# Embedding lookup, split-precision attention and top-2 mixture-of-experts layer

A Trainium2 kernel in raw Bass, and a series of changes to it. Each change is traced through the code, then its result is given.

The kernel gathers embedding rows by indirect DMA, then runs attention, normalisation and routing over 8 batches of 512 tokens, and last runs 72 expert tiles of 128 rows. The middle phase is a software pipeline: in one step `nxt`, `prv`, `nm` and `rt` are batches at lags 0, 2, 3 and 4, and the step is cut into three groups `g` of eight slots `k`. TensorE computes scores, projections and ranks into `ps`, ScalarE does exponentials, copies and normalisation, VectorE does maxima, statistics and routing, GpSimd splits operands and scatters expert lists, and the sync queue moves rows. Each engine runs its own instruction stream, and semaphores counted per batch or per group order them; `route` rises by `R` = 23 for every routed batch. The expert phase starts from the plan that `make_plan` writes in scratch cut from `xT`.

## The inputs

The reference program's inputs, by name, type and shape:

~~~text
x: int32 [8, 512]
fside_BS_values: float32 [8, 512]
L0_tok_word_emb: float32 [25426, 192]
L0_tok_tok_type_emb: float32 [2, 192]
L0_tok_pos_emb: float32 [512, 192]
L0_tok_promoter_k: float32 [25426, 64]
L0_tok_promoter_W: float32 [64, 192]
L0_tok_promoter_b: float32 [192]
L0_tok_co_exp_k: float32 [25426, 64]
L0_tok_co_exp_W: float32 [64, 192]
L0_tok_co_exp_b: float32 [192]
L0_tok_gene_family_k: float32 [25426, 64]
L0_tok_gene_family_W: float32 [64, 192]
L0_tok_gene_family_b: float32 [192]
L0_tok_peca_grn_k: float32 [25426, 64]
L0_tok_peca_grn_W: float32 [64, 192]
L0_tok_peca_grn_b: float32 [192]
L0_tok_cat_fc_W: float32 [961, 192]
L0_tok_cat_fc_b: float32 [192]
L0_tok_cat_ln_g: float32 [192]
L0_tok_cat_ln_b: float32 [192]
L0_tok_cat_proj_W: float32 [192, 192]
L0_tok_cat_proj_b: float32 [192]
L0_tok_ln_g: float32 [192]
L0_tok_ln_b: float32 [192]
L0_tok_homologous_index: int32 [25426]
L0_attn_qkv_weight: float32 [576, 192]
L0_attn_qkv_bias: float32 [576]
L0_attn_proj_weight: float32 [192, 192]
L0_attn_proj_bias: float32 [192]
L0_ffn_ln_gamma: float32 [192]
L0_ffn_ln_beta: float32 [192]
L0_ffn_router_w: float32 [192, 8]
L0_ffn_w1: float32 [8, 192, 768]
L0_ffn_w2: float32 [8, 768, 192]
~~~

## The kernel

This version passes the check below. Parts that the changes do not touch are left out, as marked.

~~~python
from contextlib import ExitStack
import concourse.bass as bass
from concourse import mybir
F32 = mybir.dt.float32
BF16 = mybir.dt.bfloat16
I32 = mybir.dt.int32
ALU = mybir.AluOpType
ACT = mybir.ActivationFunctionType
AX = mybir.AxisListType
ds = bass.ds
P = 128
NB, S = 8, 512
TPB = S // P
NT = NB * TPB
H = 192
HC = H // 2
DK, NTAB = 64, 4
NH, HD = 12, 16
HG = 4
NG = NH // HG
E, FF = 8, 768
FC = FF // P
FH = FF // 2
CAP = NB * S
DU = 8
DT = 2 * NB * S // P + E
QP = 6
QPARTS = (0, 0, 1, 0, 2, 1)
KPARTS = (0, 1, 0, 2, 0, 1)
QROWS = QP * HD
NEG = 2
ROUTING = 2600
ALPHA = 0.35
SCALE = HD ** -0.5
FUSED = ((64, 0, 1), (0, 1, 2), (64, 2, 2), (0, 3, 3))
C_ID, C_TRI, C_ONE, C_LOW, C_CAP, C_F, C_I, C_PAD, C_TOK = 0, 128, 256, 384, 448, 456, 528, 600, 601
C_PADTOK = C_TOK + NT
C_END = C_PADTOK + 1
def after(eng, sem, n):
    if not isinstance(n, int) or n > 0:
        eng.wait_ge(sem, n)
def pipeline(eng, count, unroll, lag, step, peel=1):
# ... lines 43 to 50 left out
def build_program(nc, a, out_ext):
    ctx = ExitStack()
    with ctx:
        def sb(name, shape, dt=F32):
            return ctx.enter_context(nc.sbuf_tensor(name, shape, dt))
        def sem(name):
            return ctx.enter_context(nc.semaphore(name))
        qkd = nc.dram_tensor("qk_parts", [2, 3, P, 3, S], BF16, kind="Internal").ap()
        lists = nc.dram_tensor("expert_lists", [E * CAP + P, 2], F32, kind="Internal").ap()
        xrows = nc.dram_tensor("expert_input_rows", [NB * S + P, H], F32, kind="Internal").ap()
# ... lines 61 to 80 left out
        KS = part(2 * NH * S // 2).bitcast(BF16).rearrange("p (b h s) -> p b h s", b=2, h=NH)
        QS = part(2 * NH * S // 2).bitcast(BF16).rearrange("p (b h s) -> p b h s", b=2, h=NH)
        PT = part(2 * HG * S).rearrange("p (b h s) -> p b h s", b=2, h=HG)
        VV = part(2 * TPB * NH * 32).rearrange("p (b t h d) -> p b t h d", b=2, t=TPB, h=NH)
        xs = part(2 * 2 * S).rearrange("p (b k s) -> p b k s", b=2, k=2)
        at = NH * S
        G = part(4 * 512).rearrange("p (b n) -> p b n", b=4)
        GT = part(2 * 512).rearrange("p (b n) -> p b n", b=2)
# ... lines 89 to 105 left out
        OT = sb("OT", [P, 2, NG, S])
# ... lines 107 to 121 left out
        ps = ctx.enter_context(nc.psum_tensor("ps", [P, 8, 512], F32))
# ... lines 123 to 142 left out
        def gate(e):
            e.nop(nofuse=True)
# ... lines 145 to 160 left out
            def step(i, k):
                t = tile_of(i, k, 0)
                i, k, s = t
                after(e, g_hid[k], 16 * i)
                gate(e)
                after(e, g_we[k], 16 * i)
                gate(e)
                e.dma_start(ids[:, k:k + 1], a["ids"][ds(s, 1)].rearrange("t p c -> (t p) c")).then_inc(g_id[k], 16)
                if isinstance(i, int) and i == 0 and k == 0:
                    e.wait_ge(s_zero, 1)
                after(e, t1_done, s - 3)
                gate(e)
                e.dma_start(G[:, k, 449:450], a["vals"][ds(s, 1)].rearrange("t p c -> (t p) c")).then_inc(g_val[k], 16)
# ... lines 174 to 185 left out
            def step(i, k):
                t = tile_of(i, k, 0)
                if t is not None:
                    ti, tk, s = t
                    e.wait_ge(g_id[tk], 16 * (ti + 1))
                    after(e, g_tab[tk], 16 * ti)
                    gate(e)
                    e.indirect_dma_start(out=hid[:, tk:tk + 1], out_offset=None, in_=a["homo"],
                                         in_offset=bass.IndirectOffsetOnAxis(ap=ids[:, tk:tk + 1], axis=0)).then_inc(g_hid[tk], 16)
                    after(e, t1_done, s - 3)
                    gate(e)
                    e.indirect_dma_start(out=G[:, tk, 0:H], out_offset=None, in_=a["word"],
                                         in_offset=bass.IndirectOffsetOnAxis(ap=ids[:, tk:tk + 1], axis=0)).then_inc(g_we[tk], 16)
                t = tile_of(i, k, 1)
                if t is not None:
                    ti, tk, s = t
                    e.wait_ge(g_hid[tk], 16 * (ti + 1))
                    gate(e)
                    e.indirect_dma_start(out=G[:, tk, H:H + NTAB * DK], out_offset=None, in_=a["tabs"],
                                         in_offset=bass.IndirectOffsetOnAxis(ap=hid[:, tk:tk + 1], axis=0)).then_inc(g_tab[tk], 16)
            pipeline(e, NB, 4, 1, step, 3)
        def a_pe(e):
# ... lines 208 to 220 left out
            def step(i, k):
# ... lines 222 to 237 left out
                if t := tile_of(i, k, 1):
# ... lines 239 to 241 left out
                    for c in range(4):
                        K = P if c < 3 else 66
# ... lines 244 to 408 left out
        def smoothing(e):
# ... lines 410 to 414 left out
            e.wait_ge(cs_dve, 3)
            e.scalar_tensor_tensor(z, lg, ALPHA, lw, ALU.mult, ALU.add).then_inc(cs_dve, 1)
            e.wait_ge(cs_act, 3)
            e.tensor_scalar(p2.bitcast(I32), v.bitcast(I32), 0x7F800000, None, ALU.bitwise_and).then_inc(cs_dve, 1)
            e.wait_ge(cs_dve, 5)
            e.tensor_tensor(d1, v, p2, ALU.subtract).then_inc(cs_dve, 1)
            e.scalar_tensor_tensor(d2, p2, 2.0, v, ALU.mult, ALU.subtract).then_inc(cs_dve, 1)
            e.wait_ge(cs_dve, 7)
            e.tensor_tensor(up, d1, d2, ALU.is_gt).then_inc(cs_dve, 1)
            e.wait_ge(cs_dve, 8)
            e.scalar_tensor_tensor(cs, up, 1.0, p2, ALU.add, ALU.mult).then_inc(cs_dve, 1)
            e.wait_ge(cs_dve, 9)
            e.reciprocal(ics, cs).then_inc(cs_dve, 1)
            for kt in range(2):
                e.tensor_scalar(wqkv[0:HC, kt, :], wqkv[0:HC, kt, :], cs[:, kt:kt + 1], None, ALU.mult).then_inc(w_scaled, 1)
            e.wait_ge(cs_dve, 10)
        def smoothing_act(e):
# ... lines 432 to 435 left out
            e.wait_ge(cs_dve, 4)
            e.activation(v, z, ACT.Exp).then_inc(cs_act, 1)
        s_id0 = sem("zero_fill_done")
        ics = csm[:, 11, :]
        room = xT[:, :, :, :].rearrange("p b k n -> p (b k n)")
        at = 0
        def room_part(n):
            nonlocal at
            at += n
            assert at <= NB * 2 * S
            return room[:, at - n:at]
# ... lines 447 to 476 left out
        R = 23
        R_DIF, R_SEL, R_SLOT = 2, 14, 17
        at = 3 * 2 * S
        cnt, ntl, start, stop_, shift = (room_part(E) for _ in range(5))
        nti = room_part(E).bitcast(I32)
        idx = room_part(DT)
        tef = room_part(DT)
        lt_, in_ = room_part(DT), room_part(DT)
        idi = room_part(DT).bitcast(I32)
        tei = room_part(DT).bitcast(I32)
        idr = room_part(DU).bitcast(I32)
        toki = room_part(DU).bitcast(I32)
        eg = room_part(DU * 2).rearrange("p (b n) -> p b n", b=DU)
        XG = parts[:, :, :, :].rearrange("p b j s -> p (b j s)").bitcast(F32).rearrange("p (b n) -> p b n", b=DU)
# ... lines 491 to 493 left out
        Y = sums[:, 0:2 * H].rearrange("p (b n) -> p b n", b=2)
# ... lines 495 to 510 left out
        SB = 3
        S1, S2, PVB, MISC = 0, SB, 6, 7
        NS = TPB * HG
# ... lines 514 to 524 left out
        op_done = [sem(f"out_proj_done{k}") for k in range(2)]
        def batch_of(i, kb, lag):
            i, kb = i + (kb - lag) // 2, (kb - lag) % 2
            if isinstance(i, int) and not 0 <= 2 * i + kb < NB:
                return None
            return i, kb, 2 * i + kb
# ... lines 531 to 537 left out
        def qk_job(e, i, kb, b, m, free):
# ... lines 539 to 541 left out
            e.matmul(ps[:, MISC, :], wqkv[0:HC + 1, 1, P * m:P * m + P], xs[0:HC + 1, kb, 1, :],
                     start=False, stop=True).then_inc(qk_done, 1)
        def v_job(e, i, kb, b, jj, free):
            free()
            for t in range(2):
# ... lines 547 to 553 left out
        def b_pe(e):
# ... lines 555 to 557 left out
            def p1(n, m, x):
                kb, g, h, qt = m // 3, m % 3, x // TPB, x % TPB
                after(e, max_done, NS * n + x + 1 - SB)
                e.matmul(ps[:, S1 + (NS * m + x) % SB, :], QS[0:QROWS, kb, HG * g + h, P * qt:P * qt + P],
                         KS[0:QROWS, kb, HG * g + h, :], start=True, stop=True).then_inc(p1_done, 1)
            def p2(n, m, x):
                kb, kt, h = m // 3, x // HG, HG * (m % 3) + x % HG
                after(e, exp_done, NS * n + x + 1 - SB)
                e.matmul(ps[:, S2 + (NS * m + x) % SB, :], KS[0:QROWS + NEG, kb, h, P * kt:P * kt + P],
                         QS[0:QROWS + NEG, kb, h, :], start=True, stop=True).then_inc(p2_done, 1)
            def pv(n, m, kt):
                kb, g = m // 3, m % 3
# ... lines 570 to 575 left out
                mm.then_inc(pv_done, 1)
            def turn(rt, hf):
                _, p, b = rt
                e.wait_ge(xff_ready, 2 * b + hf + 1)
                for t in range(2):
                    for kt in range(2):
# ... lines 582 to 590 left out
            def ranks(rt):
                _, p, b = rt
                one = const[:, C_ONE:C_ONE + P]
                e.wait_ge(route, R * b + R_SEL)
                e.matmul(ps[:, MISC, 0:TPB * E], const[:, C_TRI:C_TRI + P],
                         sel[:, p, :, :].rearrange("p t n -> p (t n)"), start=True, stop=False)
                for t in range(1, TPB):
                    e.matmul(ps[:, MISC, E * t:TPB * E], one,
                             sel[:, p, 0:TPB - t, :].rearrange("p t n -> p (t n)"), start=False, stop=False)
                e.matmul(ps[:, MISC, 0:TPB * E], one, cum[:, p, :].unsqueeze(1).broadcast_to((P, TPB, E)),
                         start=False, stop=True).then_inc(rank_done, 1)
            def step(i, kb):
                b = 2 * i + kb - 1
                nxt, att, prv = (batch_of(i, kb, lag) for lag in range(3))
                rt = batch_of(i, kb, 4)
                had = lambda lag: upto(b + 1 - lag, NB)
                pending = [(qk_copied, 6 * had(0)), (v_ready, 2 * had(0)), (nmt_ready, upto(3 * b - 1, NB * NG)),
# ... lines 608 to 612 left out
                def free():
                    for which, n in pending:
                        after(e, which, n)
                def job(which, n):
                    pending[:] = [(which, n)]
                for g in range(3):
# ... lines 619 to 625 left out
                    for k in range(8):
# ... lines 627 to 652 left out
                            if g == 0 and k in (4, 5, 6):
                                qk_job(e, *nxt, k - 4, free)
                                job(qk_copied, 6 * nxt[2] + 2 * (k - 3))
                            if g == 2 and k in (3, 4):
                                v_job(e, *nxt, k - 3, free)
                                job(v_ready, 2 * nxt[2] + k - 2)
                        if rt and g == 0 and k == 7:
                            free()
                            logits(rt)
                            job(route, R * rt[2] + R_DIF)
                        if rt and g == 2 and k == 0:
                            free()
                            ranks(rt)
                            job(route, R * rt[2] + R_SLOT)
                        if prv and g == 2 and k in (5, 7):
                            jj = (k - 5) // 2
                            pi, pk, pb = prv
                            e.wait_ge(ot_ready, 3 * pb + 3)
                            free()
                            for t in range(2):
                                sl = slice(P * (2 * jj + t), P * (2 * jj + t) + P)
                                for gg in range(NG):
                                    mm = e.matmul(ps[:, MISC, H * t:H * t + H], OT[:, pk, gg, sl], wo[:, gg, :],
                                                  start=gg == 0, stop=gg == NG - 1)
                            mm.then_inc(op_done[pk], 1)
                            job(h2_ready, 2 * pb + jj + 1)
            b_steps(e, step)
            e.wait_ge(route, R * NB)
            e.matmul(ps[:, PVB, 0:E], const[:, C_ONE:C_ONE + P], cum[:, NB % 2, :], start=True, stop=True).then_inc(cnt_done, 1)
        def qk_evac(e, m, i, kb):
            x = 6 * i + 3 * kb + m
            p = (3 * kb + m) % 2
            e.wait_ge(qk_done, x + 1)
            after(e, parts_ready, x - 1)
            e.activation(qk32[:, p, :], ps[:, MISC, :], ACT.Copy).then_inc(qk_copied, 1)
            if isinstance(x, int):
                if x >= 2:
                    e.wait_ge(stored[(m - 2) % 3], 16 * ((x - 2) // 3 + 1))
            else:
                e.wait_ge(stored[(m - 2) % 3], 16 * (2 * i + kb + (m - 2) // 3 + 1))
            e.activation(parts[:, p, 0, :], ps[:, MISC, :], ACT.Copy).then_inc(qk_copied, 1)
        def v_evac(e, jj, kb, x, used):
            e.wait_ge(v_done, x + 1)
            after(e, pv_done, used)
            e.activation(VV[:, kb, 2 * jj:2 * jj + 2, :, 0:HD],
                         ps[:, MISC, 0:2 * H].rearrange("p (t h d) -> p t h d", t=2, h=NH), ACT.Copy).then_inc(v_ready, 1)
        def b_act(e):
            smoothing_act(e)
            def norm(n, b):
                e.wait_ge(mv4_ready[n], TPB * b + TPB)
                e.activation(lv4[:, n, :], mv4[:, n, :, 1], ACT.Ln, bias=eps[:, 0:1]).then_inc(log4[n], 1)
                e.wait_ge(log4[n], b + 1)
                e.activation(rs4[:, n, :], lv4[:, n, :], ACT.Exp, scale=-0.5).then_inc(rs4_ready[n], 1)
            def route_act(g, k, i, kb, nm, rt):
                if rt and g == 0 and k in (1, 3):
                    hf = k // 2
                    e.wait_ge(xt4_done, 2 * rt[2] + hf + 1)
                    after(e, lg_done, rt[2])
                    e.activation(xfT[0:HC, 2 * hf:2 * hf + 2, :, :],
                                 ps[0:HC, MISC, :].rearrange("p (t k n) -> p t k n", t=2, k=2), ACT.Copy).then_inc(xt4_ready, 1)
                if nm and g == 0 and k == 7:
                    norm(0, nm[2])
                if rt and g == 1 and k == 1:
                    e.wait_ge(route, R * rt[2] + R_DIF)
                    e.activation(probs[:, :, :], dif[:, :, :], ACT.Exp).then_inc(rexp, 1)
                if nm and g == 1 and k in (4, 5):
                    b = nm[2]
                    e.wait_ge(aff_ready[0], 2 * b + 2)
                    after(e, xhat_ready, TPB * b)
                    gate(e)
                    for t in range(2 * (k - 4), 2 * (k - 4) + 2):
                        e.activation(hs[:, t, :], hall[:, ds(TPB * b + t, 1), :].rearrange("p a n -> p (a n)"),
                                     ACT.Identity, bias=nmr[:, 0, t:t + 1], scale=rs4[:, 0, t:t + 1]).then_inc(hs_ready, 1)
                if nm and g == 1 and k in (6, 7):
                    b = nm[2]
                    e.wait_ge(hs_ready, TPB * b + TPB)
                    gate(e)
                    for t in range(2 * (k - 6), 2 * (k - 6) + 2):
                        x = hall[:, ds(TPB * b + t, 1), :].rearrange("p a n -> p (a n)")
                        e.activation(x, x, ACT.Identity, bias=nmr[:, 0, t:t + 1], scale=rp1[:, t:t + 1]).then_inc(res_ready, 1)
                if nm and g == 2 and k == 1:
                    norm(1, nm[2])
                if nm and g == 2 and k in (6, 7):
                    ni, p, b = nm
                    e.wait_ge(aff_ready[1], b + 1)
                    after(e, x_out[p], 16 * ni)
                    after(e, xt4_done, 2 * (b - 1))
                    for t in range(2 * (k - 6), 2 * (k - 6) + 2):
                        e.activation(xf[:, p, t, :], hs[:, t, :], ACT.Identity, bias=nmr[:, 1, t:t + 1],
                                     scale=rs4[:, 1, t:t + 1]).then_inc(xhat_ready, 1)
            def step(i, kb):
                nxt, nm, rt = batch_of(i, kb, 0), batch_of(i, kb, 3), batch_of(i, kb, 4)
                for g in range(3):
                    neg, old, last = (group_of(i, 3 * kb + g, lag) for lag in (4, 5, 6))
                    for k in range(8):
                        if old:
                            n, m = old[2], old[1]
                            for x in (2 * k, 2 * k + 1):
# ... lines 751 to 754 left out
                                e.activation(PT[:, kt % 2, h, :], ps[:, S2 + (NS * m + x) % SB, :],
                                             ACT.Exp, scale=SCALE).then_inc(exp_done, 1)
                        if k == 1 and last:
                            e.wait_ge(pv_done, 4 * last[2] + 4)
# ... lines 759 to 765 left out
                        if k == 3 and last:
# ... lines 767 to 770 left out
                            e.wait_ge(sum_log, last[2] + 1)
                            e.activation(rsum[:, :], sums[:, :], ACT.Exp, scale=-1.0).then_inc(rsum_ready, 1)
                        if k == 3 and neg:
                            e.wait_ge(nmt_ready, neg[2] + 1)
# ... lines 775 to 785 left out
        def split(e, i, kb, m):
            x = 6 * i + 3 * kb + m
            p = (3 * kb + m) % 2
            e.wait_ge(qk_copied, 2 * x + 2)
            after(e, parts_ready, x)
            e.tensor_tensor(rest[:, :], qk32[:, p, :], parts[:, p, 0, :], ALU.subtract).then_inc(rest_done, 1)
            e.wait_ge(rest_done, x + 1)
            gate(e)
            e.tensor_copy(parts[:, p, 1, :], rest[:, :]).then_inc(mid_done, 1)
            e.wait_ge(mid_done, x + 1)
            e.tensor_tensor(parts[:, p, 2, :], rest[:, :], parts[:, p, 1, :], ALU.subtract).then_inc(parts_ready, 1)
        def b_pool(e):
# ... lines 798 to 802 left out
            e.wait_ge(b_fill, 3)
            e.memset(zero, 0.0).then_inc(c_zero, 1)
            e.wait_ge(c_zero, 1)
            e.memset(pad_entry[:, 0:1], 0.0).then_inc(c_zero, 1)
            e.wait_ge(c_zero, 2)
            e.tensor_copy(pad_entry[:, 1:2], const[:, C_PADTOK:C_PADTOK + 1]).then_inc(c_zero, 1)
            def gamma_beta(p, b, hf):
                x = xf[:, p, 2 * hf:2 * hf + 2, :]
                c = c5[:, :, :]
                e.wait_ge(xhat_ready, TPB * b + 2 * hf + 2)
                after(e, xff_ready, 2 * b + hf)
                e.tensor_tensor(c, x, lnp[:, 4, :].unsqueeze(1).broadcast_to((P, 2, H)), ALU.mult).then_inc(c5_done, 1)
                e.wait_ge(c5_done, 2 * b + hf + 1)
                e.tensor_tensor(x, c, lnp[:, 5, :].unsqueeze(1).broadcast_to((P, 2, H)), ALU.add).then_inc(xff_ready, 1)
            def before_it(b):
                e.wait_ge(route, R * b + 7)
                low = const[:, C_LOW:C_LOW + E * E].unsqueeze(1).broadcast_to((P, TPB, E * E))
                eqt = equal.rearrange("p (t e) -> p t e", t=TPB)
                e.tensor_tensor(eqt, eqt, low, ALU.mult).then_inc(route, 1)
                e.wait_ge(route, R * b + 8)
                e.tensor_tensor(above, above, equal, ALU.add).then_inc(route, 1)
            def step(i, kb):
                nxt, rt = batch_of(i, kb, 0), batch_of(i, kb, 4)
                if rt:
                    gamma_beta(rt[1], rt[2], 0)
                    gamma_beta(rt[1], rt[2], 1)
                if nxt and not (isinstance(i, int) and nxt[2] == 0):
                    for m in range(3):
                        split(e, nxt[0], nxt[1], m)
                if rt:
                    before_it(rt[2])
                    e.wait_ge(slots_ready, rt[2] + 1)
                    gate(e)
                    if isinstance(i, int) and rt[2] == 0:
                        e.wait_ge(c_pad, 64)
                    for t in range(TPB):
                        for x in range(2):
                            e.indirect_dma_start(out=lists, out_offset=bass.IndirectOffsetOnAxis(ap=slots[:, rt[1], t, x:x + 1], axis=0),
                                                 in_=entry[:, rt[1], t, x, :], in_offset=None).then_inc(scat[rt[1]], 16)
            b_steps(e, step)
        def b_sync(e):
# ... lines 844 to 867 left out
            def step(i, kb):
                nxt, nm, rt = batch_of(i, kb, 0), batch_of(i, kb, 3), batch_of(i, kb, 4)
                if rt:
                    b = rt[2]
                    e.wait_ge(xff_ready, 2 * b + 2)
                    e.dma_start(xrows[ds(S * b, S), :].rearrange("(t p) c -> p t c", p=P), xf[:, rt[1], :, :]).then_inc(x_out[rt[1]], 16)
                if nxt:
                    stacks(nxt[0], nxt[1])
                if nm:
                    b = nm[2]
                    e.wait_ge(res_ready, TPB * b + TPB)
                    e.dma_start(out_ext[ds(S * b, S), :].rearrange("(t p) c -> p t c", p=P),
                                hall[:, ds(TPB * b, TPB), :]).then_inc(res_out, 16)
            b_steps(e, step)
        def b_dve(e):
            e.wait_ge(b_fill, 3)
            e.memset(cum[:, 0, :], 0.0).then_inc(c_fill, 1)
            e.wait_ge(c_fill, 1)
            def spread(x):
                return x.unsqueeze(2).broadcast_to((P, TPB, E))
            def sums4(n, b, hf):
                for t in (2 * hf, 2 * hf + 1):
                    if n == 0:
                        gate(e)
                        e.bn_stats(st4[:, 0, t, :], hall[:, ds(TPB * b + t, 1), :].rearrange("p a n -> p (a n)")).then_inc(bn4[0], 1)
                    else:
                        e.wait_ge(hs_ready, TPB * b + TPB)
                        gate(e)
                        e.bn_stats(st4[:, 1, t, :], hs[:, t, :]).then_inc(bn4[1], 1)
            def mean_var4(n, b):
                e.wait_ge(bn4[n], TPB * b + TPB)
                after(e, rs4_ready[n], b)
                gate(e)
                for t in range(TPB):
                    e.bn_aggr(mv4[:, n, t, :], st4[:, n, t, :]).then_inc(mv4_ready[n], 1)
            def offsets(n, b):
                e.wait_ge(mv4_ready[n], TPB * b + TPB)
                e.wait_ge(rs4_ready[n], b + 1)
                after(e, (res_ready, xhat_ready)[n], TPB * b)
                if n == 0:
                    e.tensor_scalar(rp1, rs4[:, 0, :], 1.0, None, ALU.add).then_inc(aff_ready[0], 1)
                e.scalar_tensor_tensor(nmr[:, n, :], mv4[:, n, :, 0], -1.0, rs4[:, n, :], ALU.mult, ALU.mult).then_inc(aff_ready[n], 1)
            def choose(part, i, p, b):
                n = (0, 2, 5, 9)[part]
                def did(ins):
                    nonlocal n
                    n += 1
                    ins.then_inc(route, 1)
                def have(k):
                    e.wait_ge(route, R * b + k)
                if part == 0:
                    lg = ps[:, MISC, 0:TPB * E].rearrange("p (t n) -> p t n", t=TPB)
# ... lines 920 to 924 left out
                if part == 1:
                    e.wait_ge(rexp, b + 1)
                    did(e.tensor_reduce(sm, probs, AX.X, ALU.add))
                    have(3)
                    did(e.reciprocal(rs, sm))
                    have(4)
                    did(e.tensor_tensor(probs, probs, spread(rs), ALU.mult))
                    return
                ab = above.rearrange("p (t e f) -> p t e f", t=TPB, e=E)
                if part == 2:
                    q4 = probs.unsqueeze(2).broadcast_to((P, TPB, E, E))
                    p4 = probs.unsqueeze(3).broadcast_to((P, TPB, E, E))
                    eq = equal.rearrange("p (t e f) -> p t e f", t=TPB, e=E)
                    have(5)
                    did(e.tensor_tensor(eq, q4, p4, ALU.is_equal))
                    did(e.tensor_tensor(ab, q4, p4, ALU.is_gt))
                    return
                have(9)
                did(e.tensor_reduce(rk, ab, AX.X, ALU.add))
                have(10)
                did(e.tensor_scalar(sel[:, p, :, :], rk, 2.0, None, ALU.is_lt))
                did(e.tensor_scalar(first, rk, 0.0, None, ALU.is_equal))
                have(11)
# ... lines 948 to 952 left out
                assert n == 15
            def place(part, i, p, b):
                n = 15 if part == 0 else R
                def did(ins):
                    nonlocal n
                    n += 1
                    ins.then_inc(route, 1)
                def have(k):
                    e.wait_ge(route, R * b + k)
                if part == 0:
                    have(15)
                    did(e.tensor_tensor(tmp, first, probs, ALU.mult))
                    e.wait_ge(rank_done, b + 1)
                    did(e.tensor_tensor(slot, ps[:, MISC, 0:TPB * E].rearrange("p (t n) -> p t n", t=TPB),
                                        const[:, C_CAP:C_CAP + E].unsqueeze(1).broadcast_to((P, TPB, E)), ALU.add))
                    did(e.tensor_tensor(tmp2, second, probs, ALU.mult))
                    have(16)
                    did(e.tensor_reduce(pa, tmp, AX.X, ALU.add))
                    have(18)
                    did(e.tensor_reduce(pb_, tmp2, AX.X, ALU.add))
                    did(e.tensor_tensor(first, first, slot, ALU.mult))
                    have(20)
                    did(e.tensor_tensor(dn, pa, pb_, ALU.add))
                    did(e.tensor_tensor(second, second, slot, ALU.mult))
                    assert n == R
                    return
                have(22)
                e.reciprocal(rd, dn).then_inc(slot_sum, 1)
                e.tensor_reduce(sa, first, AX.X, ALU.add).then_inc(slot_sum, 1)
                have(R)
                e.tensor_reduce(sb_, second, AX.X, ALU.add).then_inc(slot_sum, 1)
                e.wait_ge(slot_sum, 3 * b + 3)
                after(e, scat[p], 128 * i)
                for x, pr_ in enumerate((pa, pb_)):
                    e.tensor_tensor(entry[:, p, :, x, 0], pr_, rd, ALU.mult).then_inc(gates_in, 1)
                    e.tensor_copy(entry[:, p, :, x, 1], const[:, ds(C_TOK + TPB * b, TPB)]).then_inc(gates_in, 1)
                e.tensor_copy(slots[:, p, :, 0], sa).then_inc(gates_in, 1)
                e.wait_ge(gates_in, 5 * b + 5)
                e.tensor_copy(slots[:, p, :, 1], sb_).then_inc(slots_ready, 1)
            def route_dve(g, k, nm, rt):
                if rt:
                    if (g, k) in ((1, 0), (1, 1), (1, 3), (1, 5)):
                        choose((k + 1) // 2, *rt)
                    if g == 2 and k in (1, 3):
                        place(k // 2, *rt)
                if nm:
                    b = nm[2]
                    if g == 0 and k in (3, 5):
                        e.wait_ge(h2_ready, 2 * b + k // 4 + 1)
                        sums4(0, b, k // 4)
                    if g == 0 and k == 6:
                        mean_var4(0, b)
                    if g == 1 and k == 1:
                        offsets(0, b)
                    if g == 1 and k in (6, 7):
                        sums4(1, b, k - 6)
                    if g == 2 and k == 0:
                        mean_var4(1, b)
                    if g == 2 and k == 5:
                        offsets(1, b)
            def x_in(i, kb, b, kt):
                if kt == 0:
                    after(e, qk_done, 3 * (b - 1))
                    after(e, v_done, 2 * (b - 1))
                e.tensor_scalar(xs[0:HC, kb, kt, :], xT[0:HC, ds(b, 1), kt, :].rearrange("p a n -> p (a n)"),
                                ics[:, kt:kt + 1], None, ALU.mult).then_inc(xs_ready, 1)
            def step(i, kb):
                nxt, prv, nm, rt = (batch_of(i, kb, lag) for lag in (0, 2, 3, 4))
# ... lines 1021 to 1026 left out
                for g in range(3):
                    cur, neg, last = (group_of(i, 3 * kb + g, lag) for lag in (3, 4, 6))
                    for k in range(8):
                        if cur:
# ... lines 1031 to 1033 left out
                            for uu in range(2):
                                x = NS * n + 2 * k + uu
                                e.wait_ge(p1_done, x + 1)
                                e.tensor_reduce(nmx[:, m % 2, 2 * (k % 2) + uu, k // 2:k // 2 + 1], ps[:, S1 + (NS * m + 2 * k + uu) % SB, :],
                                                AX.X, ALU.max, negate=True).then_inc(max_done, 1)
                        if k == 0 and neg:
                            n, m = neg[2], neg[1]
                            e.wait_ge(max_done, NS * n + NS)
                            e.tensor_copy(npt[:, m % 2, :, 0:HG], nmx[:, m % 2, :, :]).then_inc(nh_done, 1)
                            e.wait_ge(nh_done, n + 1)
                            e.tensor_tensor(npt[:, m % 2, :, HG:2 * HG], nmx[:, m % 2, :, :], npt[:, m % 2, :, 0:HG],
                                            ALU.subtract).then_inc(np_ready, 1)
                        route_dve(g, k, nm, rt)
                        if nxt and g == 0 and k in (1, 2):
                            x_in(*nxt, k - 1)
                        if k == 2 and last:
                            n = last[2]
                            e.wait_ge(pvs_ready, n + 1)
                            gate(e)
                            e.stream_shuffle(sums[:, :], pvs[:, :], [HD] * 32).then_inc(shf_done, 1)
                        if k == 4 and last:
                            n, m = last[2], last[1]
                            lk, lg = m // 3, m % 3
                            e.wait_ge(rsum_ready, n + 1)
                            after(e, op_done[lk], 2 * last[0])
                            e.tensor_tensor(OT[:, lk, lg, :], pvs[:, :], rsum[:, :], ALU.mult).then_inc(ot_ready, 1)
                        if prv and g == 2 and k in (6, 7):
                            jj = k - 6
                            e.wait_ge(op_done[prv[1]], 2 * prv[0] + jj + 1)
                            hh = hall[:, ds(4 * prv[2] + 2 * jj, 2), :].rearrange("p a n -> p (a n)")
                            e.tensor_tensor(hh, ps[:, MISC, 0:2 * H], hh, ALU.add).then_inc(h2_ready, 1)
            b_steps(e, step)
        def c_begin(e):
            e.wait_ge(h2_ready, 2 * NB)
        def c_sync(e):
            c_begin(e)
            for x in range(E):
                e.dma_start(w1[0:HC, x, :, :], a["w1"][:, x, :, :]).then_inc(s_w, 16)
                e.dma_start(w2[:, x, :, :], a["w2"][:, x, :, :]).then_inc(s_w, 16)
        def make_plan(e):
            n = 0
            def did(ins):
                nonlocal n
                n += 1
                ins.then_inc(plan, 1)
                e.wait_ge(plan, n)
            e.wait_ge(cnt_done, 1)
            did(e.tensor_copy(cnt, ps[:, PVB, 0:E]))
# ... lines 1082 to 1087 left out
            did(e.tensor_tensor(pair, ntl.unsqueeze(1).broadcast_to((P, E, E)),
                                const[:, C_LOW:C_LOW + E * E].rearrange("p (e f) -> p e f", e=E), ALU.mult))
            did(e.tensor_reduce(start, pair, AX.X, ALU.add))
            did(e.tensor_tensor(stop_, start, cnt, ALU.add))
            did(e.tensor_tensor(shift, const[:, C_CAP:C_CAP + E], start, ALU.subtract))
            did(e.tensor_scalar(shift, shift, const[:, C_PAD:C_PAD + 1], None, ALU.subtract))
            f, tile_row = const[:, C_F:C_F + DT], const[:, C_I:C_I + DT]
            did(e.tensor_scalar(idx, f, 0.0, const[:, C_PAD:C_PAD + 1], ALU.mult, ALU.add))
            did(e.tensor_scalar(tef, tile_row, start[:, 1:2], None, ALU.is_ge))
            for x in range(E):
                did(e.tensor_scalar(lt_, f, stop_[:, x:x + 1], None, ALU.is_lt))
                did(e.scalar_tensor_tensor(in_, f, start[:, x:x + 1], lt_, ALU.is_ge, ALU.mult))
                did(e.scalar_tensor_tensor(lt_, f, shift[:, x:x + 1], in_, ALU.add, ALU.mult))
                did(e.tensor_tensor(idx, idx, lt_, ALU.add))
                if x >= 2:
                    did(e.scalar_tensor_tensor(tef, tile_row, start[:, x:x + 1], tef, ALU.is_ge, ALU.add))
            did(e.tensor_copy(tei, tef))
            e.tensor_copy(idi, idx).then_inc(plan_ready, 1)
        idr_ready, tok_ready = sem("tile_entries_chosen"), sem("gate_and_tokens_kept")
        egath = [sem(f"entries_in{k}") for k in range(2)]
        gath = [sem(f"x_rows_in{k}") for k in range(DU)]
        xd_done, xd_ready, hd_done, silu_done = sem("x_turned"), sem("x_turned_ready"), sem("inner_done"), sem("silu_done")
        w1_ready = [sem(f"expert_w1_chosen{k}") for k in range(2)]
        y_done, y_ready = sem("y_done"), sem("y_ready")
# ... lines 1112 to 1122 left out
        def d_pe(e):
            e.wait_ge(s_w, 2 * E * 16)
            e.wait_ge(plan_ready, 1)
            def step(i, k):
                if t := dtile(i, k, 3):
                    ti, tk, s = t
                    e.wait_ge(xd_ready, s + 1)
                    e.wait_ge(w1_ready[0], s + 1)
                    e.wait_ge(w1_ready[1], s + 1)
                    for hf in range(2):
                        after(e, silu_done, 2 * (s - 2) + hf + 1)
                        for c in range(3):
                            f0 = FH * hf + P * c
                            for kt in range(2):
                                m = e.matmul(ps[:, 1 + 2 * (tk % 2) + hf, P * c:P * c + P], w1s[0:HC, tk % 2, kt, f0:f0 + P],
                                             xgT[0:HC, tk % 2, kt, :], start=kt == 0, stop=kt == 1)
                        m.then_inc(hd_done, 1)
                if t := dtile(i, k, 2):
                    ti, tk, s = t
                    e.wait_ge(gath[tk], 16 * (ti + 1))
                    after(e, xd_ready, s)
                    for kt in range(2):
                        m = e.transpose(ps[0:HC, 0, P * kt:P * kt + P], XG[:, tk, HC * kt:HC * kt + HC], ident)
                    m.then_inc(xd_done, 1)
                if t := dtile(i, k, 4):
                    ti, tk, s = t
                    ex_ = e.value_load(tei[0:1, ds(s, 1)], min_val=0, max_val=E - 1)
                    after(e, y_ready, s - 1)
                    for c in range(FC):
                        if c % 3 == 0:
                            e.wait_ge(silu_done, 2 * s + c // 3 + 1)
                        m = e.matmul(ps[:, 6 + tk % 2, 0:H], hT[:, tk % 2, c, :], w2[:, ds(ex_, 1), c, :].rearrange("p a n -> p (a n)"),
                                     start=c == 0, stop=c == FC - 1)
                    m.then_inc(y_done, 1)
            pipeline(e, DT // DU, DU, 4, step)
        def d_act(e):
            def step(i, k):
                if t := dtile(i, k, 3):
                    ti, tk, s = t
                    for hf in range(2):
                        e.wait_ge(hd_done, 2 * s + hf + 1)
                        after(e, y_done, s - 1)
                        e.activation(hT[:, tk % 2, 3 * hf:3 * hf + 3, :],
                                     ps[:, 1 + 2 * (tk % 2) + hf, 0:FH].rearrange("p (c n) -> p c n", c=3), ACT.Silu).then_inc(silu_done, 1)
                        if hf == 0 and (t2 := dtile(i, k, 2)):
                            dst, src = choose_w1(e, 1, t2[1], t2[2])
                            e.activation(dst, src, ACT.Copy).then_inc(w1_ready[1], 1)
                elif t2 := dtile(i, k, 2):
                    dst, src = choose_w1(e, 1, t2[1], t2[2])
                    e.activation(dst, src, ACT.Copy).then_inc(w1_ready[1], 1)
                if t := dtile(i, k, 2):
                    ti, tk, s = t
                    e.wait_ge(xd_done, s + 1)
                    after(e, hd_done, 2 * (s - 2) + 2)
                    e.activation(xgT[0:HC, tk % 2, :, :], ps[0:HC, 0, 0:2 * P].rearrange("p (k n) -> p k n", k=2),
                                 ACT.Copy).then_inc(xd_ready, 1)
# ... lines 1179 to 1188 left out
            def step(i, k):
                if t := dtile(i, k, 0):
                    ti, tk, s = t
                    after(e, y_ready, s - DU + 1)
                    e.tensor_copy(idr[:, tk:tk + 1], idi[:, ds(s, 1)]).then_inc(idr_ready, 1)
                if t := dtile(i, k, 1):
                    ti, tk, s = t
                    e.wait_ge(egath[tk % 2], 16 * (DU // 2 * ti + tk // 2 + 1))
                    after(e, added, 16 * (s - DU + 1))
                    e.tensor_copy(toki[:, tk:tk + 1], eg[:, tk, 1:2]).then_inc(tok_ready, 1)
                if t := dtile(i, k, 2):
                    dst, src = choose_w1(e, 0, t[1], t[2])
                    e.tensor_copy(dst, src).then_inc(w1_ready[0], 1)
                if t := dtile(i, k, 4):
                    ti, tk, s = t
                    e.wait_ge(y_done, s + 1)
                    after(e, added, 16 * (s - 1))
                    e.tensor_scalar(Y[:, tk % 2, :], ps[:, 6 + tk % 2, 0:H], eg[:, tk, 0:1], None, ALU.mult).then_inc(y_ready, 1)
            pipeline(e, DT // DU, DU, 4, step)
        def d_pool(e):
# ... lines 1209 to 1214 left out
            def step(i, k):
                if t := dtile(i, k, 0):
                    ti, tk, s = t
                    e.wait_ge(idr_ready, s + 1)
                    gate(e)
                    after(e, y_ready, s - DU + 1)
                    gate(e)
                    e.indirect_dma_start(out=eg[:, tk, :], out_offset=None, in_=lists,
                                         in_offset=bass.IndirectOffsetOnAxis(ap=idr[:, tk:tk + 1], axis=0)).then_inc(egath[tk % 2], 16)
                if t := dtile(i, k, 1):
                    ti, tk, s = t
                    e.wait_ge(tok_ready, s + 1)
                    gate(e)
                    after(e, xd_done, s - DU + 1)
                    gate(e)
                    e.indirect_dma_start(out=XG[:, tk, :], out_offset=None, in_=xrows,
                                         in_offset=bass.IndirectOffsetOnAxis(ap=toki[:, tk:tk + 1], axis=0)).then_inc(gath[tk], 16)
                if t := dtile(i, k, 5):
                    ti, tk, s = t
                    e.wait_ge(y_ready, s + 1)
                    gate(e)
                    after(e, added, 16 * s)
                    gate(e)
                    e.indirect_dma_start(out=out_ext, out_offset=bass.IndirectOffsetOnAxis(ap=toki[:, tk:tk + 1], axis=0),
                                         in_=Y[:, tk % 2, :], in_offset=None, compute_op=ALU.add).then_inc(added, 16)
            pipeline(e, DT // DU, DU, 5, step)
            e.wait_ge(added, 16 * DT)
        block = ctx.enter_context(nc.Block())
        @block.sync
# ... lines 1244 to 1268 left out
def host_arrays(I):
    import numpy as np
    A = {k: np.asarray(v) for k, v in I.items()}
# ... lines 1272 to 1300 left out
    k[:, C_ID:C_ID + P] = np.eye(P)
    k[:, C_TRI:C_TRI + P] = np.triu(np.ones((P, P)), 1)
    k[:, C_ONE:C_ONE + P] = 1
    k[:, C_LOW:C_LOW + E * E] = np.tril(np.ones((E, E)), -1).reshape(1, -1)
    k[:, C_CAP:C_CAP + E] = CAP * np.arange(E)
    k[:, C_F:C_F + DT] = P * np.arange(DT)[None] + np.arange(P)[:, None]
    k[:, C_I:C_I + DT] = P * np.arange(DT)
    k[:, C_PAD] = E * CAP + np.arange(P)
    k[:, C_TOK:C_TOK + NT] = P * np.arange(NT)[None] + np.arange(P)[:, None]
    k[:, C_PADTOK] = NB * S + np.arange(P)
    r["const"] = k
    return r
def kernel(**inputs):
# ... lines 1314 to 1318 left out
    aps = {n[3:]: nc.dram_tensor(n, v.shape, mybir.dt.from_np(v.dtype), kind="ExternalInput").ap() for n, v in arrays.items()}
    out = nc.dram_tensor("out_0", [NB * S + P, H], F32, kind="ExternalOutput").ap()
# ... lines 1321 to 1324 left out
~~~

## The check

Each version is built for the chip and then run in the instruction-level simulator with its race detector on. The run must end, and the outputs must be finite and agree with the reference within bounds. A version can fail by a data race (a PSUM bank conflict among them), a semaphore race, a deadlock, NaN or inf, wrong values, a read of memory that it has not written, or a refusal by the build. The simulator fills memory that was never written with NaN and refuses most reads of bytes that still belong to an earlier tile.

## Change 1, to the kernel above

~~~diff
--- before.py
+++ after.py
@@ -33,7 +33,7 @@
 ALPHA = 0.35
 SCALE = HD ** -0.5
 FUSED = ((64, 0, 1), (0, 1, 2), (64, 2, 2), (0, 3, 3))
-C_ID, C_TRI, C_ONE, C_LOW, C_CAP, C_F, C_I, C_PAD, C_TOK = 0, 128, 256, 384, 448, 456, 528, 600, 601
+C_ID, C_TRI, C_ONE, C_LOW, C_CAP, C_F, C_PAD, C_TOK = 0, 128, 256, 384, 448, 456, 528, 529
 C_PADTOK = C_TOK + NT
 C_END = C_PADTOK + 1
 def after(eng, sem, n):
@@ -481,7 +481,7 @@
         nti = room_part(E).bitcast(I32)
         idx = room_part(DT)
         tef = room_part(DT)
-        lt_, in_ = room_part(DT), room_part(DT)
+        behind, within, number = (room_part(DT * E).rearrange("p (t n) -> p t n", t=DT) for _ in range(3))
         idi = room_part(DT).bitcast(I32)
         tei = room_part(DT).bitcast(I32)
         idr = room_part(DU).bitcast(I32)
@@ -712,17 +712,17 @@
                                  ps[0:HC, MISC, :].rearrange("p (t k n) -> p t k n", t=2, k=2), ACT.Copy).then_inc(xt4_ready, 1)
                 if nm and g == 0 and k == 7:
                     norm(0, nm[2])
+                if nm and g == 1 and k in (0, 1):
+                    b = nm[2]
+                    e.wait_ge(aff_ready[0], 2 * b + 2)
+                    after(e, xhat_ready, TPB * b)
+                    gate(e)
+                    for t in range(2 * k, 2 * k + 2):
+                        e.activation(hs[:, t, :], hall[:, ds(TPB * b + t, 1), :].rearrange("p a n -> p (a n)"),
+                                     ACT.Identity, bias=nmr[:, 0, t:t + 1], scale=rs4[:, 0, t:t + 1]).then_inc(hs_ready, 1)
                 if rt and g == 1 and k == 1:
                     e.wait_ge(route, R * rt[2] + R_DIF)
                     e.activation(probs[:, :, :], dif[:, :, :], ACT.Exp).then_inc(rexp, 1)
-                if nm and g == 1 and k in (4, 5):
-                    b = nm[2]
-                    e.wait_ge(aff_ready[0], 2 * b + 2)
-                    after(e, xhat_ready, TPB * b)
-                    gate(e)
-                    for t in range(2 * (k - 4), 2 * (k - 4) + 2):
-                        e.activation(hs[:, t, :], hall[:, ds(TPB * b + t, 1), :].rearrange("p a n -> p (a n)"),
-                                     ACT.Identity, bias=nmr[:, 0, t:t + 1], scale=rs4[:, 0, t:t + 1]).then_inc(hs_ready, 1)
                 if nm and g == 1 and k in (6, 7):
                     b = nm[2]
                     e.wait_ge(hs_ready, TPB * b + TPB)
@@ -822,15 +822,16 @@
                 e.wait_ge(route, R * b + 8)
                 e.tensor_tensor(above, above, equal, ALU.add).then_inc(route, 1)
             def step(i, kb):
-                nxt, rt = batch_of(i, kb, 0), batch_of(i, kb, 4)
-                if rt:
-                    gamma_beta(rt[1], rt[2], 0)
-                    gamma_beta(rt[1], rt[2], 1)
+                nxt, nm, rt = batch_of(i, kb, 0), batch_of(i, kb, 3), batch_of(i, kb, 4)
                 if nxt and not (isinstance(i, int) and nxt[2] == 0):
                     for m in range(3):
                         split(e, nxt[0], nxt[1], m)
                 if rt:
                     before_it(rt[2])
+                if nm:
+                    gamma_beta(nm[1], nm[2], 0)
+                    gamma_beta(nm[1], nm[2], 1)
+                if rt:
                     e.wait_ge(slots_ready, rt[2] + 1)
                     gate(e)
                     if isinstance(i, int) and rt[2] == 0:
@@ -990,8 +991,10 @@
                 e.wait_ge(gates_in, 5 * b + 5)
                 e.tensor_copy(slots[:, p, :, 1], sb_).then_inc(slots_ready, 1)
             def route_dve(g, k, nm, rt):
+                if nm and g == 1 and k == 0:
+                    offsets(0, nm[2])
                 if rt:
-                    if (g, k) in ((1, 0), (1, 1), (1, 3), (1, 5)):
+                    if (g, k) in ((1, 0), (1, 2), (1, 3), (1, 5)):
                         choose((k + 1) // 2, *rt)
                     if g == 2 and k in (1, 3):
                         place(k // 2, *rt)
@@ -1091,18 +1094,24 @@
             did(e.tensor_tensor(stop_, start, cnt, ALU.add))
             did(e.tensor_tensor(shift, const[:, C_CAP:C_CAP + E], start, ALU.subtract))
             did(e.tensor_scalar(shift, shift, const[:, C_PAD:C_PAD + 1], None, ALU.subtract))
-            f, tile_row = const[:, C_F:C_F + DT], const[:, C_I:C_I + DT]
-            did(e.tensor_scalar(idx, f, 0.0, const[:, C_PAD:C_PAD + 1], ALU.mult, ALU.add))
-            did(e.tensor_scalar(tef, tile_row, start[:, 1:2], None, ALU.is_ge))
-            for x in range(E):
-                did(e.tensor_scalar(lt_, f, stop_[:, x:x + 1], None, ALU.is_lt))
-                did(e.scalar_tensor_tensor(in_, f, start[:, x:x + 1], lt_, ALU.is_ge, ALU.mult))
-                did(e.scalar_tensor_tensor(lt_, f, shift[:, x:x + 1], in_, ALU.add, ALU.mult))
-                did(e.tensor_tensor(idx, idx, lt_, ALU.add))
-                if x >= 2:
-                    did(e.scalar_tensor_tensor(tef, tile_row, start[:, x:x + 1], tef, ALU.is_ge, ALU.add))
-            did(e.tensor_copy(tei, tef))
-            e.tensor_copy(idi, idx).then_inc(plan_ready, 1)
+            f = const[:, C_F:C_F + DT].unsqueeze(2).broadcast_to((P, DT, E))
+            def per_expert(x):
+                return x.unsqueeze(1).broadcast_to((P, DT, E))
+            e.tensor_tensor(behind, f, per_expert(start), ALU.is_ge).then_inc(plan, 1)
+            e.tensor_tensor(within, f, per_expert(stop_), ALU.is_lt).then_inc(plan, 1)
+            e.tensor_tensor(number, f, per_expert(shift), ALU.add).then_inc(plan, 1)
+            n += 3
+            e.wait_ge(plan, n)
+            e.tensor_tensor(within, within, behind, ALU.mult).then_inc(plan, 1)
+            e.tensor_reduce(tef, behind, AX.X, ALU.add).then_inc(plan, 1)
+            n += 2
+            e.wait_ge(plan, n)
+            did(e.tensor_tensor(number, number, within, ALU.mult))
+            e.tensor_scalar(tei, tef, -1.0, None, ALU.add).then_inc(plan, 1)
+            e.tensor_reduce(idx, number, AX.X, ALU.add).then_inc(plan, 1)
+            n += 2
+            e.wait_ge(plan, n)
+            e.tensor_scalar(idi, idx, const[:, C_PAD:C_PAD + 1], None, ALU.add).then_inc(plan_ready, 1)
         idr_ready, tok_ready = sem("tile_entries_chosen"), sem("gate_and_tokens_kept")
         egath = [sem(f"entries_in{k}") for k in range(2)]
         gath = [sem(f"x_rows_in{k}") for k in range(DU)]
@@ -1304,7 +1313,6 @@
     k[:, C_LOW:C_LOW + E * E] = np.tril(np.ones((E, E)), -1).reshape(1, -1)
     k[:, C_CAP:C_CAP + E] = CAP * np.arange(E)
     k[:, C_F:C_F + DT] = P * np.arange(DT)[None] + np.arange(P)[:, None]
-    k[:, C_I:C_I + DT] = P * np.arange(DT)
     k[:, C_PAD] = E * CAP + np.arange(P)
     k[:, C_TOK:C_TOK + NT] = P * np.arange(NT)[None] + np.arange(P)[:, None]
     k[:, C_PADTOK] = NB * S + np.arange(P)
~~~

The change vectorises the second half of `make_plan`, packs the `const` columns without `C_I`, moves the `hs` activations to an earlier slot, runs `gamma_beta` at lag 3, and edits `route_dve`'s `offsets` and `choose` slots. Two things are to be checked: whether `gamma_beta`'s wait on `xhat_ready` can always be met, and whether `aff_ready[0]` rises by exactly two per batch, as its waiters count.

ACT raises `xhat_ready` at `g == 2`, `k in (6, 7)`, after `aff_ready[1]`, `x_out[p]` and `xt4_done` through batch b-2. Stores and turns of b-2 need `xff_ready` of b-2, given in an earlier Pool step, and `before_it` now stands ahead of `gamma_beta`. The wait can be met.

`route_dve` calls `offsets(0, nm[2])` at `g == 1 and k == 0`, and its `if nm:` block still holds `if g == 1 and k == 1:` with `offsets(0, b)`. Each call writes `rp1` and `nmr[:, 0, :]` and adds two to `aff_ready[0]`, so a batch adds four.

In batch 0 `rt` is absent. The second call waits on `mv4_ready[0]` and `rs4_ready[0]`, never on `aff_ready[0]`. The reductions between wait for `p1_done`, behind which lies `max_done` of a reduction issued before the first call. So nothing orders the second write of `rp1` after the first. The surplus count bites later: batch 1 waits for 4, which batch 0 already reached, so ACT may read old offsets.

Verdict: it fails with a data race.

Result: the version failed with a data race.

~~~text
RaceCondition: Single-core race (core 0)
WRITE(routing) without proper synchronization with prior op WRITE(routing) which is DVE instruction #634, but this WRITE is only synchronized with DVE instructions through #632.
Prior Instruction I-10068 : DVE TensorScalarPtr wait:S[route_rstd0_ready]>=1 out=[dt.float32@routing_set+2412:[[2600, 128], [1, 4]]] in=[dt.float32@routing_set+2404:[[2600, 128], [1, 4]], 1] op0=AluOpType.add reverse0=False op1=AluOpType.bypass reverse1=False apply_transpose=False is_tensor_scalar_addr=False is_scalar_tensor_tensor=False is_tensor_tensor_scan=False negate_second_output=False  update:S[scale_offset0_ready]++1
[cut]
~~~

## Change 2, to the kernel above

This one passes the check and is taken as given; a later change starts from it.

~~~diff
--- before.py
+++ after.py
@@ -597,8 +597,9 @@
                 for t in range(1, TPB):
                     e.matmul(ps[:, MISC, E * t:TPB * E], one,
                              sel[:, p, 0:TPB - t, :].rearrange("p t n -> p (t n)"), start=False, stop=False)
-                e.matmul(ps[:, MISC, 0:TPB * E], one, cum[:, p, :].unsqueeze(1).broadcast_to((P, TPB, E)),
-                         start=False, stop=True).then_inc(rank_done, 1)
+                for t in range(TPB):
+                    m = e.matmul(ps[:, MISC, E * t:E * t + E], one, cum[:, p, :], start=False, stop=t == TPB - 1)
+                m.then_inc(rank_done, 1)
             def step(i, kb):
                 b = 2 * i + kb - 1
                 nxt, att, prv = (batch_of(i, kb, lag) for lag in range(3))
@@ -806,31 +807,12 @@
             e.memset(pad_entry[:, 0:1], 0.0).then_inc(c_zero, 1)
             e.wait_ge(c_zero, 2)
             e.tensor_copy(pad_entry[:, 1:2], const[:, C_PADTOK:C_PADTOK + 1]).then_inc(c_zero, 1)
-            def gamma_beta(p, b, hf):
-                x = xf[:, p, 2 * hf:2 * hf + 2, :]
-                c = c5[:, :, :]
-                e.wait_ge(xhat_ready, TPB * b + 2 * hf + 2)
-                after(e, xff_ready, 2 * b + hf)
-                e.tensor_tensor(c, x, lnp[:, 4, :].unsqueeze(1).broadcast_to((P, 2, H)), ALU.mult).then_inc(c5_done, 1)
-                e.wait_ge(c5_done, 2 * b + hf + 1)
-                e.tensor_tensor(x, c, lnp[:, 5, :].unsqueeze(1).broadcast_to((P, 2, H)), ALU.add).then_inc(xff_ready, 1)
-            def before_it(b):
-                e.wait_ge(route, R * b + 7)
-                low = const[:, C_LOW:C_LOW + E * E].unsqueeze(1).broadcast_to((P, TPB, E * E))
-                eqt = equal.rearrange("p (t e) -> p t e", t=TPB)
-                e.tensor_tensor(eqt, eqt, low, ALU.mult).then_inc(route, 1)
-                e.wait_ge(route, R * b + 8)
-                e.tensor_tensor(above, above, equal, ALU.add).then_inc(route, 1)
             def step(i, kb):
                 nxt, rt = batch_of(i, kb, 0), batch_of(i, kb, 4)
-                if rt:
-                    gamma_beta(rt[1], rt[2], 0)
-                    gamma_beta(rt[1], rt[2], 1)
                 if nxt and not (isinstance(i, int) and nxt[2] == 0):
                     for m in range(3):
                         split(e, nxt[0], nxt[1], m)
                 if rt:
-                    before_it(rt[2])
                     e.wait_ge(slots_ready, rt[2] + 1)
                     gate(e)
                     if isinstance(i, int) and rt[2] == 0:
@@ -907,6 +889,14 @@
                 if n == 0:
                     e.tensor_scalar(rp1, rs4[:, 0, :], 1.0, None, ALU.add).then_inc(aff_ready[0], 1)
                 e.scalar_tensor_tensor(nmr[:, n, :], mv4[:, n, :, 0], -1.0, rs4[:, n, :], ALU.mult, ALU.mult).then_inc(aff_ready[n], 1)
+            def gamma_beta(p, b, hf):
+                x = xf[:, p, 2 * hf:2 * hf + 2, :]
+                c = c5[:, :, :]
+                e.wait_ge(xhat_ready, TPB * b + 2 * hf + 2)
+                after(e, xff_ready, 2 * b + hf)
+                e.tensor_tensor(c, x, lnp[:, 4, :].unsqueeze(1).broadcast_to((P, 2, H)), ALU.mult).then_inc(c5_done, 1)
+                e.wait_ge(c5_done, 2 * b + hf + 1)
+                e.tensor_tensor(x, c, lnp[:, 5, :].unsqueeze(1).broadcast_to((P, 2, H)), ALU.add).then_inc(xff_ready, 1)
             def choose(part, i, p, b):
                 n = (0, 2, 5, 9)[part]
                 def did(ins):
@@ -932,12 +922,18 @@
                     return
                 ab = above.rearrange("p (t e f) -> p t e f", t=TPB, e=E)
                 if part == 2:
+                    have(5)
                     q4 = probs.unsqueeze(2).broadcast_to((P, TPB, E, E))
                     p4 = probs.unsqueeze(3).broadcast_to((P, TPB, E, E))
                     eq = equal.rearrange("p (t e f) -> p t e f", t=TPB, e=E)
-                    have(5)
+                    low = const[:, C_LOW:C_LOW + E * E].unsqueeze(1).broadcast_to((P, TPB, E * E))
                     did(e.tensor_tensor(eq, q4, p4, ALU.is_equal))
                     did(e.tensor_tensor(ab, q4, p4, ALU.is_gt))
+                    have(6)
+                    eqt = equal.rearrange("p (t e) -> p t e", t=TPB)
+                    did(e.tensor_tensor(eqt, eqt, low, ALU.mult))
+                    have(8)
+                    did(e.tensor_tensor(above, above, equal, ALU.add))
                     return
                 have(9)
                 did(e.tensor_reduce(rk, ab, AX.X, ALU.add))
@@ -991,6 +987,8 @@
                 e.tensor_copy(slots[:, p, :, 1], sb_).then_inc(slots_ready, 1)
             def route_dve(g, k, nm, rt):
                 if rt:
+                    if g == 0 and k in (0, 1):
+                        gamma_beta(rt[1], rt[2], k)
                     if (g, k) in ((1, 0), (1, 1), (1, 3), (1, 5)):
                         choose((k + 1) // 2, *rt)
                     if g == 2 and k in (1, 3):
~~~

## Change 3, on top of change 2

~~~diff
--- before.py
+++ after.py
@@ -922,7 +922,6 @@
                     return
                 ab = above.rearrange("p (t e f) -> p t e f", t=TPB, e=E)
                 if part == 2:
-                    have(5)
                     q4 = probs.unsqueeze(2).broadcast_to((P, TPB, E, E))
                     p4 = probs.unsqueeze(3).broadcast_to((P, TPB, E, E))
                     eq = equal.rearrange("p (t e f) -> p t e f", t=TPB, e=E)
~~~

The change removes the `have(5)` call at the head of part 2 of `choose`, leaving `have(6)` and `have(8)` in place. Two things are to be checked: whether earlier reads of `equal` and `above` have finished when part 2 overwrites them, and whether the in-place multiply into `probs` from part 1 is complete before the `is_equal` and `is_gt` instructions read it.

`equal` is last read by the previous batch's product and sum, counts 8 and 9 of 23, and `above` by that sum and the `rk` reduction, count 10. Part 1's `have(4)` waits on the same queue for 23b + 4, beyond all 23 of the previous batch. Overwriting both is ordered.

Part 1 ends with the product into `probs`, which raises `route` to 23b + 5. `is_equal` and `is_gt` read `probs` before `have(6)`. While `cur` exists, the reductions at k = 3 wait for `p1_done`, behind which lies a `max_done` issued after the product. But `cur` trails `nxt` by three groups, one batch, so beside batch 5 it would belong to batch 8 of `NB` = 8 and is absent. The waits left between them, on `mv4_ready[0]`, `rs4_ready[0]`, `res_ready` and `pvs_ready`, are not for DVE work issued after the product, so nothing orders the product before `is_equal` reads.

The Trainium skill's page "VectorE: DVE Perf Modes" says the DRAIN does not make a same-engine read after write safe. Beside batch 7 `nm` and `last` are absent too, and the pair is adjacent.

Verdict: it fails with a data race.

Result: the version failed with a data race.

~~~text
RaceCondition: Single-core race (core 0)
READ(routing) without proper synchronization with prior op WRITE(routing) which is DVE instruction #1296, but this READ is only synchronized with DVE instructions through #1295.
Prior Instruction I-11338 : DVE TensorTensor wait:S[routing_steps]>=119 out=[dt.float32@routing_set+2040:[[2600, 128], [1, 32]]] in=[dt.float32@routing_set+2040:[[2600, 128], [1, 32]], dt.float32@routing_set+2304:[[2600, 128], [1, 4], [0, 8]]] op=AluOpType.mult  update:S[routing_steps]++1
Current Instruction I-11347 : DVE TensorTensor out=[dt.float32@routing_set+1784:[[2600, 128], [1, 256]]] in=[dt.float32@routing_set+2040:[[2600, 128], [8, 4], [0, 8], [1, 8]], dt.float32@routing_set+2040:[[2600, 128], [1, 32], [0, 8]]] op=AluOpType.is_equal  update:S[routing_steps]++1
~~~

## Change 4, to the kernel above

~~~diff
--- before.py
+++ after.py
@@ -481,7 +481,7 @@
         nti = room_part(E).bitcast(I32)
         idx = room_part(DT)
         tef = room_part(DT)
-        lt_, in_ = room_part(DT), room_part(DT)
+        behind, within, number = (room_part(DT * E).rearrange("p (t n) -> p t n", t=DT) for _ in range(3))
         idi = room_part(DT).bitcast(I32)
         tei = room_part(DT).bitcast(I32)
         idr = room_part(DU).bitcast(I32)
@@ -712,17 +712,17 @@
                                  ps[0:HC, MISC, :].rearrange("p (t k n) -> p t k n", t=2, k=2), ACT.Copy).then_inc(xt4_ready, 1)
                 if nm and g == 0 and k == 7:
                     norm(0, nm[2])
+                if nm and g == 1 and k in (0, 1):
+                    b = nm[2]
+                    e.wait_ge(aff_ready[0], 2 * b + 2)
+                    after(e, xhat_ready, TPB * b)
+                    gate(e)
+                    for t in range(2 * k, 2 * k + 2):
+                        e.activation(hs[:, t, :], hall[:, ds(TPB * b + t, 1), :].rearrange("p a n -> p (a n)"),
+                                     ACT.Identity, bias=nmr[:, 0, t:t + 1], scale=rs4[:, 0, t:t + 1]).then_inc(hs_ready, 1)
                 if rt and g == 1 and k == 1:
                     e.wait_ge(route, R * rt[2] + R_DIF)
                     e.activation(probs[:, :, :], dif[:, :, :], ACT.Exp).then_inc(rexp, 1)
-                if nm and g == 1 and k in (4, 5):
-                    b = nm[2]
-                    e.wait_ge(aff_ready[0], 2 * b + 2)
-                    after(e, xhat_ready, TPB * b)
-                    gate(e)
-                    for t in range(2 * (k - 4), 2 * (k - 4) + 2):
-                        e.activation(hs[:, t, :], hall[:, ds(TPB * b + t, 1), :].rearrange("p a n -> p (a n)"),
-                                     ACT.Identity, bias=nmr[:, 0, t:t + 1], scale=rs4[:, 0, t:t + 1]).then_inc(hs_ready, 1)
                 if nm and g == 1 and k in (6, 7):
                     b = nm[2]
                     e.wait_ge(hs_ready, TPB * b + TPB)
@@ -822,15 +822,16 @@
                 e.wait_ge(route, R * b + 8)
                 e.tensor_tensor(above, above, equal, ALU.add).then_inc(route, 1)
             def step(i, kb):
-                nxt, rt = batch_of(i, kb, 0), batch_of(i, kb, 4)
-                if rt:
-                    gamma_beta(rt[1], rt[2], 0)
-                    gamma_beta(rt[1], rt[2], 1)
+                nxt, nm, rt = batch_of(i, kb, 0), batch_of(i, kb, 3), batch_of(i, kb, 4)
                 if nxt and not (isinstance(i, int) and nxt[2] == 0):
                     for m in range(3):
                         split(e, nxt[0], nxt[1], m)
                 if rt:
                     before_it(rt[2])
+                if nm:
+                    gamma_beta(nm[1], nm[2], 0)
+                    gamma_beta(nm[1], nm[2], 1)
+                if rt:
                     e.wait_ge(slots_ready, rt[2] + 1)
                     gate(e)
                     if isinstance(i, int) and rt[2] == 0:
@@ -990,6 +991,8 @@
                 e.wait_ge(gates_in, 5 * b + 5)
                 e.tensor_copy(slots[:, p, :, 1], sb_).then_inc(slots_ready, 1)
             def route_dve(g, k, nm, rt):
+                if nm and g == 1 and k == 0:
+                    offsets(0, nm[2])
                 if rt:
                     if (g, k) in ((1, 0), (1, 1), (1, 3), (1, 5)):
                         choose((k + 1) // 2, *rt)
@@ -1002,8 +1005,6 @@
                         sums4(0, b, k // 4)
                     if g == 0 and k == 6:
                         mean_var4(0, b)
-                    if g == 1 and k == 1:
-                        offsets(0, b)
                     if g == 1 and k in (6, 7):
                         sums4(1, b, k - 6)
                     if g == 2 and k == 0:
@@ -1091,18 +1092,24 @@
             did(e.tensor_tensor(stop_, start, cnt, ALU.add))
             did(e.tensor_tensor(shift, const[:, C_CAP:C_CAP + E], start, ALU.subtract))
             did(e.tensor_scalar(shift, shift, const[:, C_PAD:C_PAD + 1], None, ALU.subtract))
-            f, tile_row = const[:, C_F:C_F + DT], const[:, C_I:C_I + DT]
-            did(e.tensor_scalar(idx, f, 0.0, const[:, C_PAD:C_PAD + 1], ALU.mult, ALU.add))
-            did(e.tensor_scalar(tef, tile_row, start[:, 1:2], None, ALU.is_ge))
-            for x in range(E):
-                did(e.tensor_scalar(lt_, f, stop_[:, x:x + 1], None, ALU.is_lt))
-                did(e.scalar_tensor_tensor(in_, f, start[:, x:x + 1], lt_, ALU.is_ge, ALU.mult))
-                did(e.scalar_tensor_tensor(lt_, f, shift[:, x:x + 1], in_, ALU.add, ALU.mult))
-                did(e.tensor_tensor(idx, idx, lt_, ALU.add))
-                if x >= 2:
-                    did(e.scalar_tensor_tensor(tef, tile_row, start[:, x:x + 1], tef, ALU.is_ge, ALU.add))
-            did(e.tensor_copy(tei, tef))
-            e.tensor_copy(idi, idx).then_inc(plan_ready, 1)
+            f = const[:, C_F:C_F + DT].unsqueeze(2).broadcast_to((P, DT, E))
+            def per_expert(x):
+                return x.unsqueeze(1).broadcast_to((P, DT, E))
+            e.tensor_tensor(behind, f, per_expert(start), ALU.is_ge).then_inc(plan, 1)
+            e.tensor_tensor(within, f, per_expert(stop_), ALU.is_lt).then_inc(plan, 1)
+            e.tensor_tensor(number, f, per_expert(shift), ALU.add).then_inc(plan, 1)
+            n += 3
+            e.wait_ge(plan, n)
+            e.tensor_tensor(within, within, behind, ALU.mult).then_inc(plan, 1)
+            e.tensor_reduce(tef, behind, AX.X, ALU.add).then_inc(plan, 1)
+            n += 2
+            e.wait_ge(plan, n)
+            did(e.tensor_tensor(number, number, within, ALU.mult))
+            e.tensor_scalar(tei, tef, -1.0, None, ALU.add).then_inc(plan, 1)
+            e.tensor_reduce(idx, number, AX.X, ALU.add).then_inc(plan, 1)
+            n += 2
+            e.wait_ge(plan, n)
+            e.tensor_scalar(idi, idx, const[:, C_PAD:C_PAD + 1], None, ALU.add).then_inc(plan_ready, 1)
         idr_ready, tok_ready = sem("tile_entries_chosen"), sem("gate_and_tokens_kept")
         egath = [sem(f"entries_in{k}") for k in range(2)]
         gath = [sem(f"x_rows_in{k}") for k in range(DU)]
@@ -1304,7 +1311,6 @@
     k[:, C_LOW:C_LOW + E * E] = np.tril(np.ones((E, E)), -1).reshape(1, -1)
     k[:, C_CAP:C_CAP + E] = CAP * np.arange(E)
     k[:, C_F:C_F + DT] = P * np.arange(DT)[None] + np.arange(P)[:, None]
-    k[:, C_I:C_I + DT] = P * np.arange(DT)
     k[:, C_PAD] = E * CAP + np.arange(P)
     k[:, C_TOK:C_TOK + NT] = P * np.arange(NT)[None] + np.arange(P)[:, None]
     k[:, C_PADTOK] = NB * S + np.arange(P)
~~~

The change vectorises the second half of `make_plan` over experts, stops filling the `C_I` columns, moves `offsets(0, ...)` and the `hs` activations to earlier slots, and runs `gamma_beta` at lag 3 in `b_pool`. Two things are to be checked: whether `gamma_beta`'s wait on `xhat_ready` depends on no later `b_pool` work, and whether `tei` and `idi` hold the same tile experts and entry rows as before.

ACT raises `xhat_ready` for b in the same step, after `aff_ready[1]`, `x_out[p]` and `xt4_done` through b-2. Stores and turns of b-2 need `xff_ready` of b-2, and this step's turns need that of b-1; earlier Pool steps give both. DVE reaches `offsets(1, b)` past `choose` part 3, whose `have(9)` needs `before_it`, and that now stands ahead, as does `split`. Only scatters follow, and `place` waits with `scat[p]` at 128 * i for earlier batches' scatters. The wait needs no later Pool work. ACT's moved `hs` activations now stand ahead of `rexp`, and the `aff_ready[0]` that they await comes from `offsets(0, ...)`, which stands ahead of `choose` part 1 and its wait for `rexp`, so no circle forms there.

Row 0 of `C_LOW` is zero, so `start[:, 0]` is 0 and `behind` sums to one more than the old count over experts 1 to 7; `-1.0` removes it. On partition 0, which `tei[0:1, ds(s, 1)]` reads, `f` equals the old `tile_row`. `number` times `within`, summed and raised by `C_PAD`, equals the old `idx`. Waits on `plan` follow 3, 2, 1 and 2 increments, so each operand is complete when read. The printed `room_part` calls end at column 5168 of 8192.

Verdict: it passes the check.

Result: the version passed the check.
